# A change to a kernel

A Trainium2 kernel in raw Bass. Each change is traced through the code before it is run; then its result is given, and at the end why.

## The inputs

From the reference program:

~~~python
kernel_name = 'mk_gnn_resnorm_d2_gnn_r16_b51d02'
~~~

The reference program's inputs, by name, type and shape:

~~~text
x: float32 [6250, 32]
src: int32 [106250]
dst: int32 [106250]
edge_attr_3: float32 [106250, 3]
edge_weight: float32 [106250]
edge_weight1: float32 [106250, 1]
L0_gnn_Wl: float32 [3, 32, 256]
L0_gnn_bl: float32 [3, 256]
L0_gnn_Wr: float32 [3, 32, 256]
L0_gnn_br: float32 [3, 256]
L0_gnn_att: float32 [3, 8, 32]
L0_gnn_conv_bias: float32 [3, 32]
L0_gnn_bn_gamma: float32 [3, 32]
L0_gnn_bn_beta: float32 [3, 32]
L1_gnn_w1: float32 [1, 64]
L1_gnn_b1: float32 [64]
L1_gnn_w2: float32 [64, 384]
L1_gnn_b2: float32 [384]
~~~

## The kernel

This version passes the check below. Parts that the changes do not touch are left out, as marked.

~~~python
import itertools
from contextlib import ExitStack
from math import pi, sqrt
import concourse.bass as bass
import numpy as np
from concourse import mybir
P = 128
N, C, H, LAYERS, E = 6250, 32, 8, 3, 106250
BLOCKS = -(-N // P)
NB = 4 * -(-BLOCKS // 4)
PAIR = 2 * P
PAIRS = -(-E // PAIR)
ROWS = PAIRS + 1
S6 = 6
BODIES = 8
GS = S6 * BODIES
NBODIES = 2 * -(-(PAIRS + BLOCKS - 1) // (2 * S6))
GROUPS = -(-NBODIES // BODIES)
LASTB = NBODIES - (GROUPS - 1) * BODIES
NS = NBODIES * S6
NSP = -(-NS // P) * P
KQ = NSP // P
J = 3
CH = 16
CW = J * PAIR
C1 = C + 1
HC = H * C
AGG = H * C1 + H
ZW = HC + H
BIG = 1.0e30
NOWHERE = 8192
NSLOPE = 0.2
EPS = 1e-5
SELF = NB // 2
ZS = SELF + NS
QS = NS // J + SELF
AGGS = NS + GROUPS + 1
NUMBERS = NS + 2
LAG = 3
AHEAD = 8
WIDE = 8 + 8 * 5
ALU = mybir.AluOpType
ACT = mybir.ActivationFunctionType
AX = mybir.AxisListType
F32, BF16, I32 = mybir.dt.float32, mybir.dt.bfloat16, mybir.dt.int32
F32R = mybir.dt.float32r
def steps_of(l, g, i, s):
    return l * NS + (g * BODIES + i) * S6 + s
def pin(engine, count):
    return count if isinstance(count, int) else engine.snap(count)
def gatv2_program(nc, x, src, dst, edge_w, edge_v, Wl, bl, Wr, br, att, conv_bias, gamma, beta,
                  w1, b1, w2, b2, out):
    ctx = ExitStack()
    with ctx:
        def sb(name, shape, dt=F32):
            return ctx.enter_context(nc.sbuf_tensor(name, shape, dt))
        def sem(name):
            return ctx.enter_context(nc.semaphore(name))
        def dram(name, shape, dt=F32):
            return nc.dram_tensor(name, shape, dt, kind="Internal").ap()
        table = dram("table", (P * BLOCKS, 3 * C))
        table1 = dram("table1", (P * BLOCKS, WIDE))
        keys = dram("keys", (1, NSP * PAIR + 2))
        dlocs = dram("dlocs", (1, NSP * PAIR), BF16)
        flags = dram("flags", (P, GROUPS, 3 * CW + 1), BF16)
        w_rows = dram("w_rows", (1, NSP * PAIR))
        v_edges = dram("v_edges", (P, NSP * 2 * 3))
        xn = sb("xn", [P, NB, C])
        hn = sb("hn", [P, NB, C])
        x4 = sb("x4", [P, NB, 2, 2 * C], BF16)
        acc = sb("acc", [P, NB, AGG])
        self_l = sb("self_l", [P, NB, H])
        brow = sb("brow", [1, (NBODIES + 2) * 8], I32)
        srci = sb("srci", [P, NSP, 2], I32)
        ndloc = sb("ndloc", [P, NSP, 2])
        laste = sb("laste", [P, NSP, 2])
# ... lines 77 to 92 left out
        bt = sb("bt", [P, LAYERS, C])
        idx = sb("idx", [P, 2 * S6, 2], I32)
        xg = sb("xg", [P, S6, 2, P + C])
        xs = sb("xs", [P, 2, GS, 2, C1])
        dr = sb("dr", [P, S6, PAIR], BF16)
        oht = sb("oht", [P, S6, PAIR], BF16)
# ... lines 99 to 130 left out
        psum = ctx.enter_context(nc.psum_tensor("psum", [P, 8, 512], F32))
        def z_ps(r, lo=0, hi=ZW):
            return psum[:, 2 * r:2 * r + 2, lo:hi]
        def sums_ps(r):
            return psum[:, 6 + r, 0:9 * C].rearrange("p (g t) -> p g t", t=9)
        def xt_ps(r):
            return psum[:, 4 + r, :]
        def agg_ps(r):
            return psum[:, 6 + r, 0:AGG]
        lt_ps = psum[:, 0:2, :].rearrange("p a b -> p (a b)")[:, 0:CW]
        def tp_ps(j):
            return psum[:, (2, 3, 7)[j], 0:PAIR]
        def carver(flat):
            at = [0]
            def carve(shape, dt=F32, parts=P):
                n = int(np.prod(shape))
                a = flat[0:parts, at[0]:at[0] + (n if dt != BF16 else n // 2)]
                at[0] += n if dt != BF16 else n // 2
                assert at[0] <= flat.shape[1], at
                a = a if dt == F32 else a.bitcast(dt)
                if len(shape) == 1:
                    return a
                names = "abcd"[:len(shape)]
                return a.rearrange(f"p ({' '.join(names)}) -> p {' '.join(names)}", **dict(zip(names, shape)))
            return carve
        in_acc = carver(acc[:].rearrange("p a b -> p (a b)"))
        in_xs = carver(xs[:].rearrange("p a b c d -> p (a b c d)"))
        LANE = ROWS * PAIR // P
        dsti = in_acc([LANE], I32)
# ... lines 160 to 194 left out
        HELD = 96
        feat = xg
        vec = in_l1([NSP, 2, 3])
        unit = in_l1([NS, 2, 5])
        norm = in_l1([2, NS, 2])
        acc1 = in_l1([NB, C])
        wide = xs[:].rearrange("p a b c d -> p (a b c d)")[:, 2560:2560 + NB * WIDE].rearrange("p (b c) -> p b c", b=NB)
        wb = at[0:64].rearrange("p a b -> p (a b)").rearrange("p (s e) -> p s e", s=S6)
        rp = in_l1([C])
# ... lines 204 to 210 left out
        w2e = lg[:].rearrange("p k c h -> p (k c h)")[:, 0:384]
        pb = xs[:].rearrange("p a b c d -> p (a b c d)")[:, 0:S6 * 768].rearrange("p (a e i x) -> p a e i x", a=S6, e=2, i=3)
        w2raw = xs[:].rearrange("p a b c d -> p (a b c d)")[0:65, 2048:2048 + 384]
        w1c = sb("w1c", [64, 2])
# ... lines 215 to 230 left out
        gat = [sem(f"gat{s}") for s in range(S6)]
        drl = [sem(f"drl{h}") for h in range(2)]
        front_done = sem("front_done")
        xt_done = sem("xt_done")
        xs_done = sem("xs_done")
# ... lines 236 to 245 left out
        acc_done = sem("acc_done")
        idx_done = sem("idx_done")
        xw_done = sem("xw_done")
        fl_done = sem("fl_done")
# ... lines 250 to 306 left out
        def blocks_from(engine, t, j, n):
            regs = [engine.alloc_register(f"block{next(names)}") for _ in range(n)]
            engine.load(regs, brow[0:1, t * 8 + j:t * 8 + j + n] if isinstance(t, int) else brow[0:1, bass.ds(t * 8 + j, n)])
            return [engine.snap(r, donate=True, min_val=0, max_val=BLOCKS - 1) for r in regs]
        block = ctx.enter_context(nc.Block())
# ... lines 312 to 314 left out
        WEIGHT_LOADS = 18
        COUNTS, BOUNDS, MASKS, STEPS, SEQUENCES, FIELDS = range(1, 7)
        @block.sync
        def _(sp):
# ... lines 319 to 342 left out
            sp.dma_start(firstb[:], bass.AP(tensor=dlocs.tensor, offset=0,
                                            ap=[[0, H], [GS * PAIR, GROUPS]]),
                         allow_slow_non_contiguous=True).then_inc(s_kw, 16)
            for g in range(GROUPS + 2):
# ... lines 347 to 349 left out
                if g < GROUPS:
                    sp.dma_start(kwins[g % 2], bass.AP(tensor=keys.tensor, offset=g * GS * PAIR,
                                                       ap=[[CW, CH], [0, H], [1, CW + 2]])).then_inc(s_win[g % 2], 16)
            sp.wait_ge(s_ready, 1)
# ... lines 354 to 356 left out
            def load_places(l, g, i):
                for half in range(2):
                    n = steps_of(l, g, i, 3 * half)
                    k0 = (g * BODIES + i) * S6 + 3 * half
                    sp.wait_ge(oht_done, AHEAD + n - 3)
                    sp.dma_start(dr[:, 3 * half:3 * half + 3, :].rearrange("p s e -> p (s e)"),
                                 dlocs[0, bass.ds(k0 * PAIR, 3 * PAIR)].partition_broadcast(P)).then_inc(drl[half], 16)
            with sp.Fori(0, LAYERS) as l:
                sp.wait_ge(hl_new, l + 1)
# ... lines 366 to 377 left out
            sp.wait_ge(acc_done, AHEAD + LAYERS * AGGS + 1)
            sp.dma_start(hn[:, 0:BLOCKS, :], x).then_inc(x0_in, 16)
            sp.dma_start(vec.rearrange("p k e f -> p (k e f)"), v_edges).then_inc(v_in, 16)
            sp.dma_start(w2raw[0:64], w2).then_inc(v_in, 16)
            sp.dma_start(w2raw[64:65], b2.rearrange("(o k) -> o k", o=1)).then_inc(v_in, 16)
            sp.dma_start(w1c[:, 0:1], w1.rearrange("o q -> q o")).then_inc(v_in, 16)
            sp.dma_start(w1c[:, 1:2], b1.rearrange("(q o) -> q o", o=1)).then_inc(v_in, 16)
            sp.wait_ge(x_new, LAYERS + 2)
            sp.dma_start(table1.rearrange("(p b) c -> p b c", p=P), wide[:, 0:BLOCKS, :]).then_inc(tab_new, 16)
            with sp.Fori(0, NS // S6) as i:
                for half in range(2):
                    k0 = i * S6 + 3 * half
                    sp.wait_ge(hid_done, AHEAD + k0 - 3)
                    sp.dma_start(wb[:, 3 * half:3 * half + 3, :].rearrange("p s e -> p (s e)"),
                                 w_rows[0, bass.ds(k0 * PAIR, 3 * PAIR)].partition_broadcast(64)).then_inc(wbl[half], 16)
            sp.wait_ge(x_new, LAYERS + 3)
            sp.dma_start(out, xn[:, 0:BLOCKS, :]).then_inc(s_out, 16)
            sp.wait_ge(s_out, 16)
        @block.gpsimd
        def _(pool):
            io = dict(allow_small_or_imprecise_dtypes=True)
            nc.gpsimd.iota(iota_f[:], pattern=[[1, P]], base=0, channel_multiplier=0, **io).then_inc(s_iota, 1)
            nc.gpsimd.iota(iota_p[:], pattern=[[1, 1]], base=0, channel_multiplier=1, **io).then_inc(s_iota, 1)
            nc.gpsimd.iota(iota_k, pattern=[[1, NSP]], base=0, channel_multiplier=0, **io).then_inc(s_iota, 1)
            nc.gpsimd.iota(kcol, pattern=[[P, KQ]], base=0, channel_multiplier=1, **io).then_inc(s_iota, 1)
            nc.gpsimd.iota(iota_i, pattern=[[1, P]], base=0, channel_multiplier=0).then_inc(s_iota, 1)
            nc.gpsimd.iota(part_i[:, 0:1], pattern=[[1, 1]], base=0, channel_multiplier=1).then_inc(s_iota, 1)
            nc.gpsimd.memset(xg[:], 0.0)
            pool.wait_ge(s_set, STEPS)
            for table_rows, to, done in ((src, srow, s_rows), (dst, drow, s_rows), (edge_w, wrow, s_rows2), (edge_v, vrow, s_rows2)):
                for q in range(KQ):
                    nc.gpsimd.indirect_dma_start(
                        out=to[:, q, :], out_offset=None, in_=table_rows,
                        in_offset=bass.IndirectOffsetOnAxis(ap=tci[:, q:q + 1], axis=0)).then_inc(done, 16)
            def then():
                pool.sem_inc(passed, 1)
            def number(k, s):
                nc.gpsimd.tensor_copy(idx[:, s, :], srci[:, bass.ds(k, 1), :].rearrange("p o t -> p (o t)")).then_inc(idx_done, 1)
            rowsets = xs[:].rearrange("p g s q c -> p (g s) q c")
            def keep_rows(t, to, s):
                pool.wait_ge(gat[s], 32 * t + 32)
                then()
                nc.gpsimd.tensor_copy(to, xg[:, s, :, P:P + C]).then_inc(xs_done, 1)
            def attention_body(l, i, starts):
                k0 = i * 2 * S6
                for s in range(2 * S6):
                    pool.wait_ge(front_done, AHEAD + l * ZS + k0 + s + 1 - S6)
                    pool.wait_ge(xs_done, AHEAD + l * NS + k0 + s + 1 - S6)
                    pool.wait_ge(idx_done, AHEAD + l * NUMBERS + k0 + s + 1)
                    for t in range(2):
                        then()
                        nc.gpsimd.indirect_dma_start(
                            out=xg[:, s % S6, t, 2 * C:5 * C], out_offset=None, in_=table,
                            in_offset=bass.IndirectOffsetOnAxis(ap=idx[:, s, t:t + 1], axis=0)).then_inc(gat[s % S6], 16)
                        if t == 0 and (s >= LAG or not starts):
                            to = rowsets[:, bass.ds((k0 + (2 * GS + s - LAG)) % (2 * GS), 1), :, 0:C].rearrange("p o q c -> p (o q) c") \
                                if not starts else rowsets[:, s - LAG, :, 0:C]
                            keep_rows(l * NBODIES + i * 2 + (s - LAG) // S6, to, (s - LAG) % S6)
                    number(k0 + s + 2, (s + 2) % (2 * S6))
            def self_rows(l, m, block, r):
                pool.wait_ge(gb_done, AHEAD + l * SELF + m - 1)
                two = bass.ds(block, 2) if not isinstance(block, int) else slice(block, block + 2)
                nc.gpsimd.tensor_tensor(
                    xp[:, r].rearrange("p b (h c) -> p b h c", h=H),
                    xn[:, two, :].unsqueeze(2).to_broadcast([P, 2, H, C]),
                    gate[:, 3, two, :].unsqueeze(3).to_broadcast([P, 2, H, C]),
                    ALU.mult).then_inc(xp_done, 1)
            pool.sem_inc(xs_done, AHEAD)
            pool.sem_inc(idx_done, AHEAD)
            pool.sem_inc(xp_done, AHEAD)
            pool.wait_ge(s_seq, 96)
            pool.wait_ge(s_ready, 1)
            nc.gpsimd.memset(acc[:], 0.0).then_inc(acc_done, 1)
            with pool.Fori(0, LAYERS) as l:
                pool.wait_ge(x_new, l + 1)
                then()
                for s in range(2):
                    number(s, s)
                pool.wait_ge(tab_new, 48 * (l + 1))
                then()
                attention_body(l, 0, True)
                with pool.Fori(1, NBODIES // 2) as i:
                    attention_body(l, i, False)
                for s in range(S6 - LAG, S6):
                    keep_rows((l + 1) * NBODIES - 1, rowsets[:, (NS - S6 + s) % (2 * GS), :, 0:C], s)
                pool.wait_ge(f_g, l + 1)
                then()
                for r in range(2):
                    self_rows(l, r, 2 * r, r)
                with pool.Fori(1, SELF // 2) as i:
                    for r in range(2):
                        self_rows(l, i * 2 + r, i * 4 + 2 * r, r)
                pool.wait_ge(gb_done, AHEAD + (l + 1) * SELF)
                then()
                nc.gpsimd.memset(acc[:], 0.0).then_inc(acc_done, 1)
            def gather1(k, s):
                pool.wait_ge(pa_done, HELD + k + 1 - S6)
                pool.wait_ge(pb_done, HELD + k + 1 - S6)
                then()
                for e in range(2):
                    nc.gpsimd.indirect_dma_start(
                        out=feat[:, s, e, 8:8 + WIDE], out_offset=None, in_=table1,
                        in_offset=bass.IndirectOffsetOnAxis(ap=idx[:, s, e:e + 1], axis=0)).then_inc(gat[s], 16)
            def numbers1(k, half):
                nc.gpsimd.tensor_copy(idx[:, 3 * half:3 * half + 3, :], srci[:, bass.ds(k, 3), :]).then_inc(idx_done, 1)
            def cross(i, half, batch):
                for s in range(3 * half, 3 * half + 3):
                    pool.wait_ge(gat[s], 32 * LAYERS * NBODIES + 32 * i + 32)
                f5 = feat[:, 3 * half:3 * half + 3].rearrange("p s e f -> p (s e) f")[:, :, 16:56].rearrange("p n (i v) -> p n i v", i=5)
                unit5 = unit[:, bass.ds(i * S6 + 3 * half, 3)].rearrange("p s e i -> p (s e) i")
                r5 = lambda a: unit5[:, :, a:a + 3].unsqueeze(3).to_broadcast([P, 6, 3, 8])
                t1, t2 = (tq[:, k].rearrange("p n (i v) -> p n i v", i=3) for k in (1, 2))
                pool.wait_ge(q_done, HELD + batch)
                then()
                nc.gpsimd.tensor_tensor(t1, f5[:, :, 2:5], r5(1), ALU.mult).then_inc(t_done, 1)
                nc.gpsimd.tensor_tensor(t2, f5[:, :, 1:4], r5(2), ALU.mult).then_inc(t_done, 1)
                pool.wait_ge(t_done, HELD + 2 * batch + 2)
                pool.wait_ge(pb_done, HELD + i * S6 + 3 * half - 3)
                then()
                nc.gpsimd.tensor_tensor(gq[:, half, :, :, 8:16], t1, t2, ALU.subtract).then_inc(q_done, 1)
            def gathers1(i, half, batch, before):
                k = i * S6 + 3 * half
                pool.wait_ge(idx_done, AHEAD + LAYERS * NUMBERS + batch + 1)
                gather1(k, 3 * half)
                if before is not None:
                    cross(*before)
                for s in range(1, 3):
                    gather1(k + s, 3 * half + s)
            pool.wait_ge(tab_new, 48 * LAYERS + 16)
            pool.wait_ge(l1_go, 1)
            numbers1(0, 0)
            gathers1(0, 0, 0, None)
            numbers1(3, 1)
            with pool.Fori(0, NBODIES - 1) as i:
                gathers1(i, 1, 2 * i + 1, (i, 0, 2 * i))
                numbers1(i * S6 + S6, 0)
                gathers1(i + 1, 0, 2 * i + 2, (i, 1, 2 * i + 1))
                numbers1(i * S6 + S6 + 3, 1)
            gathers1(NBODIES - 1, 1, 2 * NBODIES - 1, (NBODIES - 1, 0, 2 * NBODIES - 2))
            cross(NBODIES - 1, 1, 2 * NBODIES - 1)
        @block.tensor
        def _(pe):
# ... lines 520 to 530 left out
            for r in range(2 * KQ):
                q, e = r // 2, slice((r % 2) * P, (r % 2) * P + P)
                if r >= 2:
                    pe.wait_ge(s_trc, r - 1)
                for f, rows in enumerate((srcf, dl, lastr)):
                    pe.transpose(psum[:, 4 + 2 * (r % 2), f * P:f * P + P], rows[:, q, e], ident[:])
                for f in range(3):
                    last = pe.transpose(psum[:, 5 + 2 * (r % 2), f * P:f * P + P],
                                        vrow.rearrange("p q (e f) -> p q e f", f=3)[:, q, e, f], ident[:])
                last.then_inc(s_tr, 1)
            pe.sem_inc(front_done, AHEAD)
            pe.sem_inc(z_done, AHEAD)
            pe.sem_inc(agg_done, AHEAD)
            pe.sem_inc(gt_done, AHEAD)
            pe.sem_inc(o_done, AHEAD)
            def front(zk, mk, s, gathered, b):
                r = s % 2
                pe.wait_ge(gat[s], gathered + 32)
                pe.wait_ge(xt_done, AHEAD + zk - 1)
                for e in range(2):
                    pe.transpose(xt_ps(r)[:, e * P:(e + 1) * P], xg[:, s, e, 0:P], ident[:])
                if isinstance(b, tuple):
                    b = blocks_from(pe, b[0], b[1], 1)[0]
                pe.wait_ge(oht_done, AHEAD + mk + 1)
                for part in range(2):
                    last = pe.matmul(xt_ps(r)[0:2 * C, 0:PAIR], x4[:, bass.ds(b, 1), part, :].rearrange("p o c -> p (o c)"),
                                     oht[:, s, :], start=(part == 0), stop=(part == 1))
                last.then_inc(front_done, 1)
            def zed(l, zn, r):
                pe.wait_ge(xt_done, AHEAD + zn + 1)
                pe.wait_ge(lin_done, AHEAD + zn - 1)
                for e in range(2):
                    out_z = z_ps(r)[:, e, :]
                    rows = xt[:, r, e * P:(e + 1) * P].bitcast(F32R)
                    pe.matmul(out_z, rows, wz_hi[:, bass.ds(l, 1), :].rearrange("p o z -> p (o z)").bitcast(F32R),
                              start=True, stop=False)
                    pe.matmul(out_z, rows, wz_lo[:, bass.ds(l, 1), :].rearrange("p o z -> p (o z)").bitcast(F32R),
                              start=False, stop=False)
                    last = pe.matmul(out_z, ones_b[:], bz[:, bass.ds(l, 1), :].rearrange("p o z -> p (o z)"),
                                     start=False, stop=True)
                last.then_inc(z_done, 1)
            def aggregate(m, added, s):
                r = s % 2
                pe.wait_ge(relu_done, AHEAD + m + 1)
                pe.wait_ge(pm_done, AHEAD + m + 1)
                pe.wait_ge(px_done, AHEAD + m + 1)
                pe.wait_ge(acc_done, AHEAD + added + 1)
                for e in range(2):
                    last = pe.matmul(agg_ps(r), oh[:, s % 3, e, :], px[:, s % 3, e, :], start=(e == 0), stop=(e == 1))
                last.then_inc(agg_done, 1)
            def pe_body(l, g, i, a, b, ends_group):
                k0 = (g * BODIES + i) * S6
                gathered = pin(pe, (l * NBODIES + g * BODIES + i) * 32)
                z0 = pin(pe, l * ZS + k0)
                m0 = pin(pe, l * NS + k0)
                added = pin(pe, l * AGGS + g - 1 + k0 - GS)
                fronts = min(S6, S6 - 4 if ends_group else S6) if a else 0
                at_blocks = blocks_from(pe, g * BODIES + i + 1, 0, fronts) if fronts else None
                for s in range(S6):
                    if s < fronts:
                        front(z0 + (s + 4), m0 + (s + 4), (s + 4) % S6, gathered + 32 * ((s + 4) // S6), at_blocks[s])
                    if b:
                        aggregate(m0 + (s - GS), added + s, s)
                    if a and (s + 2 < S6 or not ends_group):
                        zed(l, z0 + (s + 2), s % 2)
            def pe_group(l, g, a, b, n=BODIES):
                with pe.Fori(0, n - 1) as i:
                    pe_body(l, g, i, a, b, False)
                pe_body(l, g, n - 1, a, b, True)
            def early_fronts(l, g, steps):
                for s in steps:
                    front(l * ZS + g * GS + s, l * NS + g * GS + s, s, (l * NBODIES + g * BODIES) * 32, (g * BODIES, 2 + s))
            def pe_maxima(l, g, more):
                q = l * GROUPS + g
                pe.wait_ge(r_done, AHEAD + l * ZS + ((g + 1) * GS if more else NS))
                for k in range(2 * J):
                    last = pe.transpose(lt_ps[:, k * P:(k + 1) * P], lg[:, k].rearrange("p c h -> p (c h)"), ident[:])
# ... lines 608 to 626 left out
                if more:
                    zed(l, l * ZS + (g + 1) * GS, 0)
                    early_fronts(l, g + 1, (3,))
                    pe.wait_ge(c_mg, (q + 1) * J)
                    zed(l, l * ZS + (g + 1) * GS + 1, 1)
            def self_front(l, m, r):
                pe.wait_ge(xw_done, AHEAD + l * SELF + m + 1)
                pe.wait_ge(xt_done, AHEAD + l * ZS + NS + m - 1)
                for e in range(2):
                    last = pe.transpose(xt_ps(r)[:, e * P:(e + 1) * P], xw[:, r, e, :], ident[:])
                last.then_inc(front_done, 1)
            def transposed_sums(l, m, r):
                pe.wait_ge(gb_done, AHEAD + l * SELF + m + 1)
                pe.wait_ge(at_done, AHEAD + l * SELF + m - 1)
                for e in range(2):
                    for j in range(2):
                        last = pe.transpose(psum[:, 2 * r, e * HC + j * P:e * HC + (j + 1) * P], gb[:, r, e, j * P:(j + 1) * P], ident[:])
                last.then_inc(gt_done, 1)
            def layer_output(l, m, r):
                pe.wait_ge(at_done, AHEAD + l * SELF + m + 1)
                pe.wait_ge(h_done, AHEAD + l * SELF + m - 1)
                for e in range(2):
                    for j in range(2):
                        last = pe.matmul(psum[:, 4 + r, e * C:(e + 1) * C], at[:, r, e * HC + j * P:e * HC + (j + 1) * P],
                                         wn[:, bass.ds(l, 1), j, :].rearrange("p o c -> p (o c)"),
                                         start=(j == 0), stop=(j == 1))
                last.then_inc(o_done, 1)
            with pe.Fori(0, LAYERS) as l:
                pe.wait_ge(x4_new, l + 1)
                early_fronts(l, 0, (0, 1, 2, 3))
                for s in range(2):
                    zed(l, l * ZS + s, s)
                pe_group(l, 0, True, False)
                with pe.Fori(1, GROUPS - 1) as g:
                    pe_maxima(l, g - 1, True)
# ... lines 662 to 664 left out
                for i in range(LASTB, BODIES):
                    pe_body(l, GROUPS - 1, i, False, True, True)
                pe_maxima(l, GROUPS - 1, False)
                pe_group(l, GROUPS, False, True, LASTB)
                for r in range(2):
                    self_front(l, r, r)
                with pe.Fori(0, SELF // 2 - 1) as i:
                    for r in range(2):
                        zed(l, l * ZS + NS + i * 2 + r, r)
                    for r in range(2):
                        self_front(l, i * 2 + 2 + r, r)
                for r in range(2):
                    zed(l, l * ZS + NS + SELF - 2 + r, r)
                transposed_sums(l, 0, 0)
                with pe.Fori(0, SELF // 2 - 1) as i:
# ... lines 680 to 691 left out
            def radial(k, r):
                pe.wait_ge(hid_done, AHEAD + k + 1)
                pe.wait_ge(pa_done, HELD + k - 1)
                pe.wait_ge(pb_done, HELD + k - 1)
                for e in range(2):
                    rows = hid[:, r, e * P:(e + 1) * P]
                    last = pe.matmul(psum[:, 2 * r + e, 0:HC + P], rows, w2e[:], start=True, stop=True)
                last.then_inc(rr_done, 1)
            def sum_messages(k, s, batch):
                r = s % 2
                pe.wait_ge(oh1_done, AHEAD + k + 1)
                pe.wait_ge(msg_done, HELD + batch + 1)
                pe.wait_ge(pb_done, HELD + k + 1)
                pe.wait_ge(ad_done, HELD + k - 1)
                parts = sums_ps(r)
                for e in range(2):
                    prod = pb[:, s, e].rearrange("p i (u t) -> p (i u) t", t=16)
                    for h in range(2):
                        pe.matmul(parts[:, 0:24, 0:8], oh[:, r, e, :], prod[:, :, 8 * h:8 * h + 8],
                                  start=(e == 0 and h == 0), stop=(e == 1 and h == 1))
                for e in range(2):
                    last = pe.matmul(parts[:, :, 8], oh[:, r, e, :], msg[:, s // 3, 2 * (s % 3) + e, 0:C], start=(e == 0), stop=(e == 1))
                last.then_inc(ag1_done, 1)
            radial(0, 0)
            for s in range(3):
                radial(s + 1, (s + 1) % 2)
            with pe.Fori(0, NS // S6 - 1) as i:
                for s in range(3):
                    radial(i * S6 + 3 + s + 1, s % 2)
                    sum_messages(i * S6 + s, s, 2 * i)
                for s in range(3):
                    radial(i * S6 + 6 + s + 1, (s + 1) % 2)
                    sum_messages(i * S6 + 3 + s, 3 + s, 2 * i + 1)
            for s in range(3):
                if s < 2:
                    radial(NS - 3 + s + 1, s % 2)
                sum_messages(NS - S6 + s, s, NS // 3 - 2)
            for s in range(3):
                sum_messages(NS - 3 + s, 3 + s, NS // 3 - 1)
        @block.scalar
        def _(act):
            op = nc.scalar
            act.sem_inc(xt_done, AHEAD)
            act.sem_inc(lin_done, AHEAD)
            act.sem_inc(pm_done, AHEAD)
            act.sem_inc(abs_done, AHEAD)
            act.sem_inc(relu_done, AHEAD)
            act.sem_inc(xw_done, AHEAD)
            act.sem_inc(at_done, AHEAD)
            act.wait_ge(s_ready, 2)
            def one_hot(m, k, r):
                act.wait_ge(agg_done, AHEAD + m - 2)
                act.wait_ge(relu_done, AHEAD + m)
                for e in range(2):
                    last = op.activation(dist[:, e, :], iota_f[:], ACT.Abs,
                                         bias=ndloc[:, bass.ds(k, 1), e])
                last.then_inc(abs_done, 1)
                act.wait_ge(abs_done, AHEAD + m + 1)
                op.activation(oh[:, r], dist[:], ACT.Relu, bias=1.0, scale=-1.0).then_inc(relu_done, 1)
            def keep(zk, s):
                r = s % 2
                act.wait_ge(front_done, AHEAD + zk + 1)
                act.wait_ge(z_done, AHEAD + zk - 1)
                op.copy(xt[:, r, :].bitcast(F32R), xt_ps(r)[:, 0:PAIR]).then_inc(xt_done, 1)
            def linear(zn, r):
                act.wait_ge(u_done, AHEAD + zn + 1)
                op.copy(u[:, r, :, :, C], z_ps(r, HC, ZW)).then_inc(lin_done, 1)
            def weights_of(m, k, i, s):
                c, j = i * 2 + s // J, s % J
                one_hot(m, k, s % 3)
                op.copy(px[:, s % 3, :, H * C1:AGG],
                        mg[:, 2 * j:2 * j + 2, bass.ds(c, 1), :].rearrange("p e o h -> p e (o h)")).then_inc(pm_done, 1)
            def act_body(l, g, i, a, b, ends_group, ends_b=None):
                k0 = pin(act, (g * BODIES + i) * S6)
                z0 = pin(act, l * ZS + k0)
                m0 = pin(act, l * NS + k0 - GS)
                for s in range(S6):
                    if a:
                        linear(z0 + s, s % 2)
                    if b and (s + 1 < S6 or not (ends_group if ends_b is None else ends_b)):
                        weights_of(m0 + (s + 1), k0 + (s + 1 - GS), i, s + 1)
                    if a and (s + 3 < S6 or not ends_group):
                        keep(z0 + (s + 3), s + 3)
            def act_group(l, g, a, b, n=BODIES, more_b=0):
                if a:
                    keep(l * ZS + g * GS + 2, 2)
                if b:
                    weights_of(l * NS + (g - 1) * GS, (g - 1) * GS, 0, 0)
                with act.Fori(0, n - 1) as i:
                    act_body(l, g, i, a, b, False)
                act_body(l, g, n - 1, a, b, True, more_b == 0)
                for i in range(n, n + more_b):
                    act_body(l, g, i, False, b, False, i == n + more_b - 1)
            def act_maxima(l, g, more):
                q = l * GROUPS + g
                if more:
                    keep(l * ZS + (g + 1) * GS, 0)
                    keep(l * ZS + (g + 1) * GS + 1, 1)
                act.wait_ge(c_fx, q + 1)
                op.activation(fix[:, 2:3], fix[:, 1:2], ACT.Exp).then_inc(c_fe, 1)
                for j in range(J):
                    act.wait_ge(c_sub, q * J + j + 1)
                    op.activation(pg[:, 2 * j:2 * j + 2], lg[:, 2 * j:2 * j + 2], ACT.Exp).then_inc(c_pg, 1)
                act.wait_ge(c_mg, (q + 1) * J)
            def self_rows(l, m, r):
                act.wait_ge(front_done, AHEAD + l * ZS + NS + m - 1)
                pair = bass.ds(m * 2, 2) if not isinstance(m, int) else slice(m * 2, m * 2 + 2)
                twice = xw[:, r].rearrange("p e (q t c) -> p t e q c", q=2, t=2)
                op.copy(twice[:, 0], hn[:, pair, :].unsqueeze(2).to_broadcast([P, 2, 2, C]))
                op.copy(twice[:, 1], x_lo[:, pair, :].unsqueeze(2).to_broadcast([P, 2, 2, C])).then_inc(xw_done, 1)
            def self_keep(l, m, r):
                act.wait_ge(front_done, AHEAD + l * ZS + NS + m + 1)
                act.wait_ge(z_done, AHEAD + l * ZS + NS + m - 1)
                op.copy(xt[:, r, :].bitcast(F32R), xt_ps(r)[:, 0:PAIR]).then_inc(xt_done, 1)
            with act.Fori(0, LAYERS) as l:
                act.wait_ge(x_new, l + 1)
                keep(l * ZS, 0)
                keep(l * ZS + 1, 1)
                act_group(l, 0, True, False)
                with act.Fori(1, GROUPS - 1) as g:
                    act_maxima(l, g - 1, True)
                    act_group(l, g, True, True)
                act_maxima(l, GROUPS - 2, True)
                act_group(l, GROUPS - 1, True, True, LASTB, BODIES - LASTB)
                act_maxima(l, GROUPS - 1, False)
                act_group(l, GROUPS, False, True, LASTB)
                for r in range(2):
                    self_rows(l, r, r)
                with act.Fori(0, SELF // 2 - 1) as i:
                    for r in range(2):
                        self_keep(l, i * 2 + r, r)
                    for r in range(2):
                        self_rows(l, i * 2 + 2 + r, r)
                    for r in range(2):
                        linear(l * ZS + NS + i * 2 + r, r)
                for r in range(2):
                    self_keep(l, SELF - 2 + r, r)
                for r in range(2):
                    linear(l * ZS + NS + SELF - 2 + r, r)
                act.wait_ge(f_exp, l + 1)
                op.activation(gate[:, 0:2], gate[:, 0:2], ACT.Exp).then_inc(f_gate, 1)
                with act.Fori(0, SELF // 2) as i:
                    for r in range(2):
                        m = l * SELF + i * 2 + r
                        act.wait_ge(gt_done, AHEAD + m + 1)
                        act.wait_ge(o_done, AHEAD + m - 1)
                        op.copy(at[:, r, 0:2 * HC], psum[:, 2 * r, 0:2 * HC]).then_inc(at_done, 1)
                act.wait_ge(n_var, l + 1)
                op.activation(hsum[:, 2, :], hsum[:, 2, :], ACT.Sqrt).then_inc(n_sqrt, 1)
            for counter in (hid_done, oh1_done, abs1_done, fq_done):
                act.sem_inc(counter, AHEAD)
            act.wait_ge(ln_var, 1)
            op.activation(stat[:, 1, :], stat[:, 1, :], ACT.Sqrt).then_inc(ln_sqrt, 1)
            act.wait_ge(ln_var, 2)
            op.activation(norm[:, 0], norm[:, 0], ACT.Sqrt).then_inc(ln_sqrt, 1)
            act.wait_ge(l1_go, 1)
            def hidden(k, s, t):
                act.wait_ge(wbl[s // 3], 16 * t + 16)
                act.wait_ge(rr_done, AHEAD + k - 1)
                op.activation(hid[0:64, s % 2, :], wb[:, s, :], ACT.Relu, bias=w1c[:, 1:2], scale=w1c[:, 0:1]).then_inc(hid_done, 1)
            def one_hot1(k, r):
                act.wait_ge(ag1_done, AHEAD + k - 1)
                act.wait_ge(oh1_done, AHEAD + k)
                for e in range(2):
                    last = op.activation(dist[:, e, :], iota_f[:], ACT.Abs, bias=ndloc[:, bass.ds(k, 1), e])
                last.then_inc(abs1_done, 1)
                act.wait_ge(abs1_done, AHEAD + k + 1)
                op.activation(oh[:, r], dist[:], ACT.Relu, bias=1.0, scale=-1.0).then_inc(oh1_done, 1)
            def vectors(i, half, batch):
                for s in range(3 * half, 3 * half + 3):
                    act.wait_ge(gat[s], 32 * LAYERS * NBODIES + 32 * i + 32)
                act.wait_ge(pb_done, HELD + i * S6 + 3 * half - 3)
                op.copy(gq[:, half, :, :, 0:8], feat[:, 3 * half:3 * half + 3, :, 16:40].rearrange("p s e (i v) -> p (s e) i v", i=3)).then_inc(fq_done, 1)
            def act_step(i, s, batch, starts, ends):
                k = i * S6 + s
                if not ends or s + 2 < S6:
                    hidden(k + 2, (s + 2) % S6, i + (s + 2) // S6)
                if not starts or s >= 2:
                    one_hot1(k - 2, s % 2)
                if s % 3 == 1 and (not ends or s < 3):
                    vectors(i + (s + 2) // S6, (s // 3 + 1) % 2, batch + 1)
            hidden(0, 0, 0)
            hidden(1, 1, 0)
            vectors(0, 0, 0)
            for s in range(S6):
                act_step(0, s, s // 3, True, False)
            with act.Fori(1, NS // S6 - 1) as i:
                for s in range(S6):
                    act_step(i, s, 2 * i + s // 3, False, False)
            for s in range(S6):
                act_step(NS // S6 - 1, s, NS // 3 - 2 + s // 3, False, True)
            for k in (NS - 2, NS - 1):
                one_hot1(k, k % 2)
# ... lines 885 to 887 left out
        def _(v):
            op = nc.vector
            def seq(instruction):
                v.drain()
                return instruction
# ... lines 893 to 949 left out
            op.tensor_copy(by_body[:, 0, 2:S6], psum[0:1, 3, 0:S6 - 2])
            op.tensor_copy(by_body[:, 1:NBODIES + 1, 0:S6], psum[0:1, 3, S6 - 2:S6 - 2 + NS].rearrange("o (t j) -> o t j", j=S6))
            op.tensor_scalar(bcol, steps[:, :, 0], float(P), None, ALU.mult)
            seq(op.tensor_tensor(tcol, kcol, steps[:, :, 1], ALU.add))
# ... lines 954 to 1041 left out
            def one_hot_t(loaded, zk, s):
                v.wait_ge(drl[s // 3 % 2], loaded + 16 * (s // S6) + 16)
                v.wait_ge(front_done, AHEAD + zk + 1 - S6)
                op.tensor_scalar(oht[:, s % S6, :], dr[:, s % S6, :], iota_p[:, 0:1], None, ALU.is_equal).then_inc(oht_done, 1)
            def weighted(l, zn, r):
                v.wait_ge(z_done, AHEAD + zn + 1)
                v.wait_ge(r_done, AHEAD + zn - 1)
                op.scalar_tensor_tensor(
                    u[:, r, :, :, 0:C], z_ps(r, 0, HC).rearrange("p e (h c) -> p e h c", h=H), 0.0,
                    atts[:, bass.ds(l, 1), :].rearrange("p o (h c) -> p o h c", h=H).to_broadcast([P, 2, H, C]),
                    ALU.max, ALU.mult).then_inc(u_done, 1)
            def over_channels(zn, r, to):
                v.wait_ge(u_done, AHEAD + zn + 1)
                v.wait_ge(lin_done, AHEAD + zn + 1)
                op.tensor_reduce(to, u[:, r], AX.X, ALU.add).then_inc(r_done, 1)
            def logits_at(c, j):
                return lg[:, 2 * j:2 * j + 2, bass.ds(c, 1) if not isinstance(c, int) else slice(c, c + 1), :].rearrange("p e o h -> p e (o h)")
            def weigh_rows(m, ring, i, s):
                r, c, j = s % 3, i * 2 + s // J, s % J
                v.wait_ge(xs_done, AHEAD + m + 1)
                v.wait_ge(agg_done, AHEAD + m - 2)
                rows = xs[:].rearrange("p g s q c -> p (g s) q c")[:, bass.ds(ring + s, 1), :, :].rearrange("p o e c -> p (o e) c")
                op.tensor_tensor(
                    px[:, r, :, 0:H * C1].rearrange("p e (h c) -> p e h c", h=H),
                    rows.unsqueeze(2).to_broadcast([P, 2, H, C1]),
                    pg[:, 2 * j:2 * j + 2, bass.ds(c, 1), :].rearrange("p e o h -> p e (o h)").unsqueeze(3).to_broadcast([P, 2, H, C1]),
                    ALU.mult).then_inc(px_done, 1)
            def add_sums(m, added, r, b):
                v.wait_ge(agg_done, AHEAD + m + 1)
                v.wait_ge(acc_done, AHEAD + added + 2)
                sums = acc[:, bass.ds(b, 1), :].rearrange("p o a -> p (o a)")
                op.tensor_tensor(sums, sums, agg_ps(r), ALU.add).then_inc(acc_done, 1)
# ... lines 1074 to 1107 left out
            def early_places(l, g, steps):
                for s in steps:
                    one_hot_t((l * NBODIES + g * BODIES) * 16, l * ZS + g * GS + s, s)
            open_f, open_b = fl[:, CW + 1:2 * CW + 1], fl[:, 2 * CW + 1:3 * CW + 1]
            def running(l, g):
                q = l * GROUPS + g
                v.wait_ge(fl_done, 16 * q + 16)
                op.tensor_scalar(ends[:, 2, :], mask_c[:], open_f[:, CW - 1:CW], None, ALU.mult)
                op.tensor_scalar(ends[:, 3, :], mask_c[:], open_b[:, 0:1], None, ALU.mult)
                v.wait_ge(c_lt, q + 1)
                op.tensor_tensor_scan(run_f, fl[:, 0:CW], lt_ps, -BIG, ALU.add, ALU.max)
                op.tensor_tensor_scan(run_b[:, ::-1], fl[:, 1:CW + 1][:, ::-1], lt_ps[:, ::-1], -BIG, ALU.add, ALU.max)
            def maxima(l, g, more):
# ... lines 1121 to 1167 left out
                seq(op.tensor_scalar(fixn[:], psum[:, 6, 0:H], 1.0, None, ALU.add))
                v.wait_ge(acc_done, AHEAD + l * AGGS + 1 + g * (GS + 1))
                sums = acc[:, bass.ds(b, 1), 0:H * C1].rearrange("p o (h c) -> p (o h) c", h=H)
                op.tensor_tensor(sums, sums, fixn[:].unsqueeze(2).to_broadcast([P, H, C1]), ALU.mult).then_inc(acc_done, 1)
# ... lines 1172 to 1176 left out
            def blocks(m):
                return bass.ds(m * 2, 2) if not isinstance(m, int) else slice(m * 2, m * 2 + 2)
            def normalized(l, m, r):
                out_g = gb[:, r].rearrange("p b (h c) -> p b h c", h=H)
                v.wait_ge(gt_done, AHEAD + l * SELF + m - 1)
                seq(op.tensor_tensor(out_g, acc[:, blocks(m), 0:H * C1].rearrange("p b (h c) -> p b h c", h=H)[:, :, :, 0:C],
                                     gate[:, 2, blocks(m), :].unsqueeze(3).to_broadcast([P, 2, H, C]), ALU.mult))
                v.wait_ge(xp_done, AHEAD + l * SELF + m + 1)
                op.tensor_tensor(out_g, out_g, xp[:, r].rearrange("p b (h c) -> p b h c", h=H), ALU.add).then_inc(gb_done, 1)
            def residuals(l, i):
                v.wait_ge(o_done, AHEAD + l * SELF + i * 2 + 2)
                here = hn[:, bass.ds(i * 4, 4), :] if not isinstance(i, int) else hn[:, i * 4:i * 4 + 4, :]
                rows = xn[:, bass.ds(i * 4, 4), :] if not isinstance(i, int) else xn[:, i * 4:i * 4 + 4, :]
                seq(op.scalar_tensor_tensor(here.rearrange("p (r b) c -> p r (b c)", r=2), psum[:, 4:6, 0:2 * C], 1.0 / H,
                                            cb2[:, bass.ds(l, 1), :].to_broadcast([P, 2, 2 * C]), ALU.mult, ALU.add))
                seq(op.scalar_tensor_tensor(here, here, slope[:, bass.ds(l, 1)], here, ALU.mult, ALU.max))
                op.tensor_tensor(here, here, rows, ALU.add).then_inc(h_done, 2)
            with v.Fori(0, LAYERS) as l:
                v.sem_inc(x_new, 1)
# ... lines 1196 to 1221 left out
                v.wait_ge(acc_done, AHEAD + (l + 1) * AGGS)
                v.wait_ge(r_done, AHEAD + (l + 1) * ZS)
                sums = acc[:, :, 0:H * C1].rearrange("p b (h c) -> p b h c", h=H)
                den, top = sums[:, :, :, C], acc[:, :, H * C1:AGG]
# ... lines 1226 to 1327 left out
            def prepare(i, half, batch):
                for s in range(3 * half, 3 * half + 3):
                    v.wait_ge(gat[s], 32 * LAYERS * NBODIES + 32 * i + 32)
                f5 = feat[:, 3 * half:3 * half + 3].rearrange("p s e f -> p (s e) f")[:, :, 16:56].rearrange("p n (i v) -> p n i v", i=5)
                unit5 = unit[:, bass.ds(i * S6 + 3 * half, 3)].rearrange("p s e i -> p (s e) i")
                v.wait_ge(dt_done, HELD + batch)
                op.tensor_tensor(tq[:, 0].rearrange("p n (i v) -> p n i v", i=3), f5[:, :, 0:3],
                                 unit5[:, :, 0:3].unsqueeze(3).to_broadcast([P, 6, 3, 8]), ALU.mult).then_inc(dm_done, 1)
            def scalar_product(i, half, batch):
                v.wait_ge(pa_done, HELD + i * S6 + 3 * half - 3)
                v.wait_ge(dm_done, HELD + batch + 1)
                op.tensor_reduce(feat[:, 3 * half:3 * half + 3].rearrange("p s e f -> p (s e) f")[:, :, 0:8],
                                 tq[:, 0].rearrange("p n (i v) -> p n v i", i=3), AX.X, ALU.add).then_inc(dt_done, 1)
            def block_of(k):
                t, j = k
                return blocks_from(v, t, 2 + j if j < S6 - 2 else j - (S6 - 2) + 8, 1)[0]
# ... lines 1344 to 1371 left out
            def messages(k, half, batch):
                v.wait_ge(pr_done, HELD + k + 3)
                op.tensor_tensor(msg[:, half, :, 0:24].rearrange("p n (i u) -> p n i u", u=8),
                                 msg[:, half, :, 32:40].unsqueeze(2).to_broadcast([P, 6, 3, 8]),
                                 unit[:, bass.ds(k, 3)].rearrange("p s e i -> p (s e) i")[:, :, 0:3].unsqueeze(3).to_broadcast([P, 6, 3, 8]),
                                 ALU.mult).then_inc(msg_done, 1)
            def sum_inputs(k, s):
                v.wait_ge(ag1_done, AHEAD + k + 1)
                v.wait_ge(ad_done, HELD + k)
                op.tensor_reduce(rp, sums_ps(s % 2), AX.X, ALU.add).then_inc(rp_done, 1)
            def add_messages(k, b):
                v.wait_ge(rp_done, HELD + k + 1)
                sums = acc1[:, bass.ds(b, 1), :].rearrange("p o c -> p (o c)")
                op.tensor_tensor(sums, sums, rp, ALU.add).then_inc(ad_done, 1)
            def two_batches(i, starts):
                k = i * S6
                for s in range(3):
                    products(k + 3 + s, 3 + s, 2 * i + 1, k + s, None if starts and s == 0 else k + s - 1,
                             (i + 1, 0, 2 * i + 2) if s == 2 else None, (i, s - 1) if s else (i - 1, S6 - 1))
                messages(k + 3, 1, 2 * i + 1)
                for s in range(3):
                    products(k + 6 + s, s, 2 * i + 2, k + 3 + s, k + 2 + s,
                             (i + 1, 1, 2 * i + 3) if s == 2 else None, (i, 2 + s))
                messages(k + 6, 0, 2 * i + 2)
# ... lines 1396 to 1416 left out
_INS = ['x', 'src', 'dst', 'edge_weight', 'edge_attr_3', 'L0_gnn_Wl', 'L0_gnn_bl', 'L0_gnn_Wr', 'L0_gnn_br',
        'L0_gnn_att', 'L0_gnn_conv_bias', 'L0_gnn_bn_gamma', 'L0_gnn_bn_beta',
        'L1_gnn_w1', 'L1_gnn_b1', 'L1_gnn_w2', 'L1_gnn_b2']
def kernel(**inputs):
# ... lines 1421 to 1424 left out
    for name in _INS:
# ... lines 1426 to 1434 left out
        args.append(nc.dram_tensor(name, a.shape, mybir.dt.from_np(a.dtype), kind="ExternalInput").ap())
    args.append(nc.dram_tensor("out", (P, BLOCKS, C), F32, kind="ExternalOutput").ap())
# ... lines 1437 to 1441 left out
~~~

## The check

Each version is built for the chip and then run in the instruction-level simulator with its race detector on. The run must end, and the outputs must be finite and agree with the reference within bounds. A version can fail by a data race, a semaphore race, a deadlock, NaN or inf, wrong values, a read of memory that it has not written, or a refusal by the build. The simulator fills memory that was never written with NaN and refuses most reads of bytes that still belong to an earlier tile. The race detector takes semaphore waits and drains, with what follows from them, as order. Queue order serves between TensorE's matmuls and transposes, except in the row-tile case below; on another engine it does not order a compute instruction's write after an earlier compute instruction's read, whatever the distance. It also counts as data races, when nothing orders them, two engines on one PSUM bank and 32-partition quadrant, reads included; two matmuls from different row tiles of one tiling mode into one bank and quadrant; and two Pool instructions in which different Q7 cores both read or both write the same 16 partitions, the cores being counted from each operand's start partition. A wait on an engine's compute instruction covers its earlier compute instructions. Most reads of SBUF or PSUM bytes last written under another tensor's name are refused, padding included.

## Change 1, to the kernel above

~~~diff
--- before.py
+++ after.py
@@ -35,8 +35,7 @@
 ZS = SELF + NS
 QS = NS // J + SELF
 AGGS = NS + GROUPS + 1
-NUMBERS = NS + 2
-LAG = 3
+NUMBERS = NBODIES + 1
 AHEAD = 8
 WIDE = 8 + 8 * 5
 ALU = mybir.AluOpType
@@ -411,29 +410,26 @@
                         in_offset=bass.IndirectOffsetOnAxis(ap=tci[:, q:q + 1], axis=0)).then_inc(done, 16)
             def then():
                 pool.sem_inc(passed, 1)
-            def number(k, s):
-                nc.gpsimd.tensor_copy(idx[:, s, :], srci[:, bass.ds(k, 1), :].rearrange("p o t -> p (o t)")).then_inc(idx_done, 1)
-            rowsets = xs[:].rearrange("p g s q c -> p (g s) q c")
-            def keep_rows(t, to, s):
-                pool.wait_ge(gat[s], 32 * t + 32)
-                then()
-                nc.gpsimd.tensor_copy(to, xg[:, s, :, P:P + C]).then_inc(xs_done, 1)
-            def attention_body(l, i, starts):
+            def numbers(k, half):
+                rows = srci[:, bass.ds(k, S6), :] if not isinstance(k, int) else srci[:, k:k + S6, :]
+                nc.gpsimd.tensor_copy(idx[:, half * S6:half * S6 + S6, :], rows).then_inc(idx_done, 1)
+            def attention_body(l, i):
                 k0 = i * 2 * S6
+                z0 = pin(pool, l * ZS + k0)
+                m0 = pin(pool, l * NS + k0)
+                copied = pin(pool, l * NUMBERS + i * 2)
                 for s in range(2 * S6):
-                    pool.wait_ge(front_done, AHEAD + l * ZS + k0 + s + 1 - S6)
-                    pool.wait_ge(xs_done, AHEAD + l * NS + k0 + s + 1 - S6)
-                    pool.wait_ge(idx_done, AHEAD + l * NUMBERS + k0 + s + 1)
+                    pool.wait_ge(front_done, AHEAD + z0 + s + 1 - S6)
+                    pool.wait_ge(xs_done, AHEAD + m0 + s + 1 - S6)
+                    if s % S6 == 0:
+                        pool.wait_ge(idx_done, AHEAD + copied + s // S6 + 1)
                     for t in range(2):
                         then()
                         nc.gpsimd.indirect_dma_start(
                             out=xg[:, s % S6, t, 2 * C:5 * C], out_offset=None, in_=table,
                             in_offset=bass.IndirectOffsetOnAxis(ap=idx[:, s, t:t + 1], axis=0)).then_inc(gat[s % S6], 16)
-                        if t == 0 and (s >= LAG or not starts):
-                            to = rowsets[:, bass.ds((k0 + (2 * GS + s - LAG)) % (2 * GS), 1), :, 0:C].rearrange("p o q c -> p (o q) c") \
-                                if not starts else rowsets[:, s - LAG, :, 0:C]
-                            keep_rows(l * NBODIES + i * 2 + (s - LAG) // S6, to, (s - LAG) % S6)
-                    number(k0 + s + 2, (s + 2) % (2 * S6))
+                    if s % S6 == 2:
+                        numbers(k0 + s // S6 * S6 + S6, 1 - s // S6)
             def self_rows(l, m, block, r):
                 pool.wait_ge(gb_done, AHEAD + l * SELF + m - 1)
                 two = bass.ds(block, 2) if not isinstance(block, int) else slice(block, block + 2)
@@ -442,7 +438,6 @@
                     xn[:, two, :].unsqueeze(2).to_broadcast([P, 2, H, C]),
                     gate[:, 3, two, :].unsqueeze(3).to_broadcast([P, 2, H, C]),
                     ALU.mult).then_inc(xp_done, 1)
-            pool.sem_inc(xs_done, AHEAD)
             pool.sem_inc(idx_done, AHEAD)
             pool.sem_inc(xp_done, AHEAD)
             pool.wait_ge(s_seq, 96)
@@ -451,15 +446,12 @@
             with pool.Fori(0, LAYERS) as l:
                 pool.wait_ge(x_new, l + 1)
                 then()
-                for s in range(2):
-                    number(s, s)
+                numbers(0, 0)
                 pool.wait_ge(tab_new, 48 * (l + 1))
                 then()
-                attention_body(l, 0, True)
+                attention_body(l, 0)
                 with pool.Fori(1, NBODIES // 2) as i:
-                    attention_body(l, i, False)
-                for s in range(S6 - LAG, S6):
-                    keep_rows((l + 1) * NBODIES - 1, rowsets[:, (NS - S6 + s) % (2 * GS), :, 0:C], s)
+                    attention_body(l, i)
                 pool.wait_ge(f_g, l + 1)
                 then()
                 for r in range(2):
@@ -733,6 +725,7 @@
             op = nc.scalar
             act.sem_inc(xt_done, AHEAD)
             act.sem_inc(lin_done, AHEAD)
+            act.sem_inc(xs_done, AHEAD)
             act.sem_inc(pm_done, AHEAD)
             act.sem_inc(abs_done, AHEAD)
             act.sem_inc(relu_done, AHEAD)
@@ -753,6 +746,9 @@
                 act.wait_ge(front_done, AHEAD + zk + 1)
                 act.wait_ge(z_done, AHEAD + zk - 1)
                 op.copy(xt[:, r, :].bitcast(F32R), xt_ps(r)[:, 0:PAIR]).then_inc(xt_done, 1)
+            def keep_rows(ring, s):
+                op.copy(xs[:].rearrange("p g s q c -> p (g s) q c")[:, bass.ds(ring, 1) if not isinstance(ring, int) else slice(ring, ring + 1), :, 0:C].rearrange("p o q c -> p (o q) c"),
+                        xg[:, s % S6, :, P:P + C]).then_inc(xs_done, 1)
             def linear(zn, r):
                 act.wait_ge(u_done, AHEAD + zn + 1)
                 op.copy(u[:, r, :, :, C], z_ps(r, HC, ZW)).then_inc(lin_done, 1)
@@ -765,6 +761,7 @@
                 k0 = pin(act, (g * BODIES + i) * S6)
                 z0 = pin(act, l * ZS + k0)
                 m0 = pin(act, l * NS + k0 - GS)
+                ring = pin(act, g % 2 * GS + i * S6) if a else None
                 for s in range(S6):
                     if a:
                         linear(z0 + s, s % 2)
@@ -772,9 +769,11 @@
                         weights_of(m0 + (s + 1), k0 + (s + 1 - GS), i, s + 1)
                     if a and (s + 3 < S6 or not ends_group):
                         keep(z0 + (s + 3), s + 3)
+                        keep_rows(ring + (s + 3), s + 3)
             def act_group(l, g, a, b, n=BODIES, more_b=0):
                 if a:
                     keep(l * ZS + g * GS + 2, 2)
+                    keep_rows(g % 2 * GS + 2, 2)
                 if b:
                     weights_of(l * NS + (g - 1) * GS, (g - 1) * GS, 0, 0)
                 with act.Fori(0, n - 1) as i:
@@ -785,8 +784,9 @@
             def act_maxima(l, g, more):
                 q = l * GROUPS + g
                 if more:
-                    keep(l * ZS + (g + 1) * GS, 0)
-                    keep(l * ZS + (g + 1) * GS + 1, 1)
+                    for s in range(2):
+                        keep(l * ZS + (g + 1) * GS + s, s)
+                        keep_rows((g + 1) % 2 * GS + s, s)
                 act.wait_ge(c_fx, q + 1)
                 op.activation(fix[:, 2:3], fix[:, 1:2], ACT.Exp).then_inc(c_fe, 1)
                 for j in range(J):
@@ -805,8 +805,9 @@
                 op.copy(xt[:, r, :].bitcast(F32R), xt_ps(r)[:, 0:PAIR]).then_inc(xt_done, 1)
             with act.Fori(0, LAYERS) as l:
                 act.wait_ge(x_new, l + 1)
-                keep(l * ZS, 0)
-                keep(l * ZS + 1, 1)
+                for s in range(2):
+                    keep(l * ZS + s, s)
+                    keep_rows(s, s)
                 act_group(l, 0, True, False)
                 with act.Fori(1, GROUPS - 1) as g:
                     act_maxima(l, g - 1, True)
~~~

### Trace

1. The diff, hunk by hunk.
 - Constants: `NUMBERS` goes from `NS + 2` to `NBODIES + 1`, and `LAG` is gone.
 - Pool helpers: `number` (one step's indices) becomes `numbers` (six steps, half of `idx`). Pool's `keep_rows` goes, with its wait on `gat[s]`. `attention_body` gets pinned counts, one `idx_done` wait per six steps, and one index copy at `s % S6 == 2`.
 - Pool prologue: `pool.sem_inc(xs_done, AHEAD)` is removed.
 - Pool layer loop: it opens with `numbers(0, 0)`, and the tail of `keep_rows` is removed.
 - ScalarE: it seeds `xs_done` and gains `keep_rows` (reads `xg`, writes `xs`) after each attention `keep`, in the body, the group start, `act_maxima` and the layer start.

2. Constants. BLOCKS = 49 and PAIRS = 416. NBODIES = 2·ceil(464/12) = 78, GROUPS = 10, LASTB = 6. NS = 468, NSP = 512, SELF = 26, ZS = 494. NUMBERS is now 79.

3. Count of `idx_done`. Each layer gives one from `numbers(0, 0)` and two from each of 39 bodies, so 79.
 - Body 0, s=0 waits AHEAD+1, met by `numbers(0, 0)`. At s=6 it waits AHEAD+2, met by the copy at s=2.
 - Body 1, s=0 waits AHEAD+3, met by the copy at s=8 of body 0.
 - Body 38 waits 77 and 78. Its last copy is the 79th.
 - The second phase waits `AHEAD + LAYERS * NUMBERS + batch + 1`, which is consistent.
 The largest row read is `srci[468:474]`, inside 512. The counts close.

4. Index values. At s=2, `numbers(k0 + 6, 1)` fills slots 6..11 for steps k0+6..k0+11. At s=8, `numbers(k0 + 12, 0)` fills slots 0..5 for the next body. The gather reads `idx[:, s, t:t + 1]` with s in 0..11, so the values match, and read after write is held by the wait at s=0 or s=6.

5. Count of `xs_done` on ScalarE. The layer start gives 2. A group of n bodies gives 1 at its start, 6 for each of n−1 bodies and 3 in the last, so 6n−2. Each `act_maxima` with `more` gives 2. Nine groups of 48 plus 36 make 468 = NS. `weigh_rows` waits AHEAD+m+1, and the gather waits AHEAD+m0+s−5, meaning step s−6 has been kept. The seed of 8 comes from ScalarE, and no Pool increment remains. Does that leave mixed incrementers? No, ScalarE alone increments it.

6. Ring position. The old position was the step mod 96. The new one is `g % 2 * GS + i * S6 + s`, and 48g+6i+s mod 96 is the same number. Group 9 uses 48..83, and the next layer starts at 0. Reuse of slot n follows step n−96. ScalarE has already waited `agg_done` in `one_hot` at about step n−50, and that aggregate waited `px_done`, which follows the `xs` read. Closed by `act.wait_ge(agg_done, AHEAD + m - 2)`. The unit column C is not touched.

7. Does ScalarE read `xg` before the gather lands? `keep` waits `front_done` at zk+1, and the `front` for that step waited `gat[s] >= gathered + 32`, the full count for both gathers. `keep_rows` comes right after it. The next gather into the slot waits `xs_done`, so write after read on `xg` closes too. An SBUF-to-SBUF fp32 copy on ScalarE is legal, and both sides have shape [P, 2, 32].

8. Can the move deadlock? Gather n waits for keep n−6. Keep n−6 stands behind `linear(n−9)`, which needs z of step n−9, whose gather is older. At a group boundary `act_maxima` keeps steps 0 and 1 before `c_fx`, and the early front 3 needs gathers whose waits reach back to step −3. No cycle shows in the printed lines. `pe_maxima` and `maxima` are partly left out.

9. Waits that went with the removed Pool block. Old `keep_rows` waited `gat` of step s−3 at every step, and the old `number` at step s rewrote the slot last used at step s−10. What orders the new bulk overwrite after the gathers that read the old indices?
 - Take body i≥1, s=2, with k0=12 and l=0. `numbers(18, 1)` writes `idx[:, 6:12]`.
 - Its previous readers are the gathers of steps 6..11.
 - Waits passed by then: `front_done >= AHEAD + 12 + 2 + 1 − 6` = AHEAD+9, so fronts 0..8 are done, and through them the gathers of steps 0..8.
 - `xs_done >= AHEAD + 9` likewise reaches step 8.
 - The `idx_done` wait at s=0 is for the copy made at s=8 of body 0, right after gather 8 was issued. It cannot reach past step 8 either.
 Gathers 9, 10 and 11 read `idx[:, 9]`, `idx[:, 10]` and `idx[:, 11]`, and nothing waits on them before the copy.

10. Does another line cover gathers 9..11? `then()` only increments `passed`, and no Pool line waits on it. Pool queue order remains. If the offsets are read by the asynchronous DMA, issue order gives nothing: the Trainium skill's DMA page names the completion semaphore as the ordering a kernel author has. If Pool's own cores read them while building descriptors, this is a write after an earlier read on Pool, which the check does not take as ordered at any distance. The Trainium skill's GPSIMD page also says that consecutive Pool instructions are no barrier between Q7 cores, and descriptor generation runs on a pair of cores while the copy runs on all eight. Nothing closes this.

11. The other half. At s=8 of body 0, `numbers(12, 0)` writes slots 0..5. The waits reach `front_done` AHEAD+3, steps 0..2. Gathers 3, 4 and 5 are uncovered, so the overlap first arises in the first body. The last body repeats it at s=8, with steps 459..461 uncovered.

12. Second phase for comparison. `numbers1(i * S6 + S6, 0)` rewrites slots 0..2 only after `cross(i, 0, ...)` waited `gat[0..2]` for that trip. Half 1 follows `cross(i, 1, ...)`. These are ordered by explicit gather waits, which the new attention body lacks.

13. Layer start. `numbers(0, 0)` follows the `x_new` wait. The previous layer's gathers are consumed by fronts before that layer's output, and VectorE waited `xp_done`, a later Pool instruction than the last copy. In body 0, s=2, slots 6..11 were last read in the previous layer, so that write is covered.

14. Weighing. The ScalarE move, ring, counts and liveness close. The index overwrite at s=8 and s=2 lacks an order against three steps of gathers. The values may well come out right in the simulated timing, so the fault is one of ordering, met first in body 0 of layer 0. The forecast is a data race on `idx`. The remaining doubt is whether the detector records the offset read of an indirect DMA in a way that exposes it.

Verdict before the run: it fails with a data race (chance of passing: 33 in 100).

### Result

The version failed with a data race.

~~~text
RaceCondition: Single-core race (core 0)
WRITE(idx) without proper synchronization with prior op READ(idx) that updates gat4 to 16, but this WRITE only waited on gat4 >= 0.
Prior Instruction I-415 :  PL DMACopy out=[dt.float32@xg_set+1344:[[1920, 128], [1, 96]]] in=[dt.float32@table_set:[[96, 6272], [1, 96]], dt.int32@idx_set+8:[[24, 128], [1, 1]], R[Pool_last_index_413]] queue=qPoolDynamic mode=Copy oob_is_err=True cce_op=AluOpType.bypass single_packet=False ant_dge_precooked=False  update:S[gat4]+=16
Current Instruction I-479 :  PL TensorCopy out=[dt.int32@idx_set:[[24, 128], [1, 12]]] in=[dt.int32@srci_set+24:[[1024, 128], [1, 12]]]  update:S[idx_done]++1
~~~

## Trying a fix

Step 11 found it: I-415 is gather 4, reading `idx[:, 4, 0:1]`; I-479 is `numbers(12, 0)` at `s = 8`. Step 9 is the same slip at `s = 2`. Copying at residue 5 lets the existing `front_done` wait cover all six previous readers, without new waits.

~~~diff
--- before.py
+++ after.py
@@ -429,5 +429,5 @@
                             out=xg[:, s % S6, t, 2 * C:5 * C], out_offset=None, in_=table,
                             in_offset=bass.IndirectOffsetOnAxis(ap=idx[:, s, t:t + 1], axis=0)).then_inc(gat[s % S6], 16)
-                    if s % S6 == 2:
+                    if s % S6 == S6 - 1:
                         numbers(k0 + s // S6 * S6 + S6, 1 - s // S6)
             def self_rows(l, m, block, r):
~~~

At s=5 `front_done` reaches step k0-1, and at s=11 step k0+5: exactly the last readers of the half to be overwritten, and each front waited for both its gathers. The copy count and its place before the next `idx_done` wait stay, so the 79 per layer still close and no cycle is added. The remaining risk is a second fault in the ScalarE copies or left-out lines, hidden by this early race. Chance of passing: 87 in 100.

The patched version passed the check.

The run confirms that the later copy removes the race; the patched version was not run on a chip. It cures the fault: the same counts now cover all six previous readers of each half. It gives up the copy's lead over its first use, since the `idx_done` wait comes at the next step, while waits on `gat` at residue 2 would have kept it. The batching and the ScalarE move stay. No other place needs mending.

## Why change 1 failed

The deciding rule comes from the check's statement: the race detector takes semaphore waits and drains, with what follows from them, as order, and none that Pool has passed covers the indirect DMA's read of `idx` before the copy's write. The Trainium skill's DMA page likewise names the completion semaphore as the order.

Before the change, `number` at step s rewrote the slot of step s − 10, while the `front_done` and `xs_done` waits already reached s − 6. Whether a chip would be harmed depends on when the indirect DMA reads its offsets; not run.

The trace in hindsight. Steps 9 to 11 decided it. Step 11 names the exact copy, at s = 8 of the first body, which the message confirms. One claim there is false: "Gathers 3, 4 and 5 are uncovered". Gather 3 is covered through the `z_done` wait in `keep` of step 2, since PE issues `zed` of step 0 after the front of step 3. Only 4 and 5 are open. Step 14's "three steps of gathers" repeats the miscount for that copy. Step 9's "at every step" is slightly too wide: the old `keep_rows` was skipped at the first three steps of a layer, by `(s >= LAG or not starts)`; the verdict does not rest on it. Step 9's 9..11 recounts correctly, as does step 11's 459..461. Step 8's finding of no cycle rested partly on the left-out parts of `maxima` and `pe_maxima`; the patched version keeps the ScalarE move and ends. The failing run settles step 14's doubt: the detector does record the offset read of an indirect DMA.

To carry over. When per-step copies of DMA offsets are merged into one block copy, find every gather that still reads the block, and check that the waits already passed, including those inherited through other engines, cover the completion of each.
